# A change to a kernel

A Trainium2 kernel in raw Bass. Each change is traced through the code before it is run; then its result is given, and at the end why.

## The inputs

From the reference program:

~~~python
kernel_name = 'mk_conv_preact_d2_conv_nchw64_r2_425499'
~~~

The reference program's inputs, by name, type and shape:

~~~text
x: float32 [16, 32, 128, 128]
L0_conv_att_w1: float32 [17, 32]
L0_conv_bn_gamma: float32 [17]
L0_conv_bn_beta: float32 [17]
L0_conv_att_w2: float32 [4, 17]
L0_conv_weight: float32 [4, 32, 1, 3, 3]
L0_conv_conv1_w: float32 [32, 32]
L0_conv_conv1_b: float32 [32]
L1_conv_w_hidden: float32 [192, 32]
L1_conv_w_dw: float32 [192, 1, 3, 3]
L1_conv_norm_w: float32 [64]
L1_conv_norm_b: float32 [64]
L1_conv_w_out: float32 [32, 64]
~~~

## The kernel

This version passes the check below. Parts that the changes do not touch are left out, as marked.

~~~python
from contextlib import ExitStack
from itertools import islice
import numpy as np
import concourse.bass as bass
from concourse import mybir
EPS = 1e-5
TEMPERATURE = 30.0
X_SCALE = 256.0
TINY = 1e-30
TABLES = {"tables": (("identity", 128), ("inverse", 256), ("w_out", 64)),
          "weights": (("quarter_mean", 128), ("eye", 32), ("w1", 128), ("w2", 4), ("dyn_w", 36), ("conv1", 32),
                      ("conv1_b", 1), ("gamma", 1), ("beta", 1), ("hidden_qk", 32), ("dw_qk", 9), ("hidden_v", 32),
                      ("dw_v", 9), ("norm_w", 1), ("norm_b", 1))}
def constants():
    p = np.arange(128)
    same_channel = (p[:, None] % 32 == p[None, :] % 32).astype(np.float32)
    out = {"identity": np.eye(128, dtype=np.float32), "quarter_mean": same_channel / 4}
    out["eye"] = np.tile(np.eye(32, dtype=np.float32), (4, 1))
    u, v = np.divmod(np.arange(64), 8)
    mirror = 8 * (-u % 8) + -v % 8
    real = np.flatnonzero(mirror == np.arange(64))
    pairs = np.flatnonzero(mirror > np.arange(64))
# ... lines 23 to 28 left out
        dy, dx = tap // 3, tap % 3
# ... lines 30 to 32 left out
    row, tap = np.divmod(np.arange(72), 9)
# ... lines 34 to 39 left out
    out["inverse"] = np.tile(inverse, (4, 1)).astype(np.float32)
    return out
def build(nc, t, out):
    f32, f16 = mybir.dt.float32, mybir.dt.float16
    ALU, ACT, X_AXIS = mybir.AluOpType, mybir.ActivationFunctionType, mybir.AxisListType.X
    x = t["x"]
    NB, C, H, W = x.shape
    PIX = H * W
    Q = 4
    QPIX = PIX // Q
    NCH = QPIX // 512
    WP = W + 2
    HALF = H // 2 + 2
    BAND = H // Q + 2
    WIN = 100
    LAST = 2 * NB - 1
    def dram(name, shape, dt):
        return nc.dram_tensor(name, shape, dt, kind="Internal").ap()
    x2_d = dram("x2_d", [NB, C, PIX], f32)
    xn_d = dram("xn_d", [NB, 2, C, H + 2, WP], f16)
    ctx = ExitStack()
    with ctx:
        def sb(name, cols, dt=f32, rows=128):
            return ctx.enter_context(nc.sbuf_tensor(name, [rows, cols], dt))[:, :]
        banks = [ctx.enter_context(nc.psum_tensor(f"bank{i}", [128, 512], f32))[:, :] for i in range(8)]
        def semaphore(name):
            return ctx.enter_context(nc.semaphore(name))
        def positive(value):
            return not isinstance(value, int) or value > 0
        s_small_in = semaphore("small_in")
        s_x_in = [semaphore(f"x_in{s}") for s in range(3)]
        s_x2_out = [semaphore(f"x2_out{s}") for s in range(3)]
        s_pads_stored = semaphore("pads_stored")
        s_xn_out = semaphore("xn_out")
        s_transforms_in = semaphore("transforms_in")
        s_xs_in = [semaphore(f"xs_in{s}") for s in range(2)]
        s_res_in = semaphore("res_in")
        s_out_stored = semaphore("out_stored")
        s_x_edges = semaphore("x_edges")
        s_pads_zero = semaphore("pads_zero")
        s_pool_consts = semaphore("pool_consts")
        s_win_room = semaphore("win_room")
        s_prep = semaphore("prep")
        s_prep_qk = semaphore("prep_qk")
        s_prep_v = semaphore("prep_v")
        s_qk_t = semaphore("qk_t")
        s_v_t = semaphore("v_t")
        s_hidden_hi = semaphore("hidden_hi")
        s_v_hi = semaphore("v_hi")
        s_low_qk = semaphore("low_qk")
        s_low_parts = semaphore("low_parts")
        s_taps_mm = semaphore("taps_mm")
        s_taps = semaphore("taps")
        s_g_mm = semaphore("g_mm")
        s_g_ready = semaphore("g_ready")
        s_st = {k: semaphore(f"st{k}") for k in (1, 2)}
        s_mv = semaphore("mv")
        s_mean_mm = semaphore("mean_mm")
        s_dev = semaphore("dev")
        s_dev_sq = semaphore("dev_sq")
        s_varq = semaphore("varq")
        s_var_mm = semaphore("var_mm")
        s_ve = semaphore("ve")
        s_rstd = semaphore("rstd")
        s_neg_mean = semaphore("neg_mean")
        s_centred = semaphore("centred")
        s_halo_zero = semaphore("halo_zero")
        s_shift1 = semaphore("shift1")
        s_quarter_xn = semaphore("quarter_xn")
        s_pooled_mm = semaphore("pooled_mm")
        s_pooled = semaphore("pooled")
        s_hid_mm = semaphore("hid_mm")
        s_hid = semaphore("hid")
        s_hid_relu = semaphore("hid_relu")
        s_logit_mm = semaphore("logit_mm")
        s_neg_max = semaphore("neg_max")
        s_neg_max_t = semaphore("neg_max_t")
        s_gate_exp = semaphore("gate_exp")
        s_gate_den = semaphore("gate_den")
        s_gate = semaphore("gate")
        s_chan_scale = semaphore("chan_scale")
        s_exps = semaphore("exps")
        s_exp_inv = semaphore("exp_inv")
        s_att = semaphore("att")
        s_att_mm = semaphore("att_mm")
        s_att_all = semaphore("att_all")
        s_agg = semaphore("agg")
        s_taps_w = semaphore("taps_w")
        s_conv_w = semaphore("conv_w")
        s_conv_mm = semaphore("conv_mm")
        s_x2_ready = semaphore("x2_ready")
        s_scale2 = semaphore("scale2")
        s_shift2 = semaphore("shift2")
        s_xh_ready = semaphore("xh_ready")
        s_x2n_ready = semaphore("x2n_ready")
        s_xl_ready = semaphore("xl_ready")
        s_win_ready = semaphore("win_ready")
        s_hidden_mm = semaphore("hidden_mm")
        s_h_ready = semaphore("h_ready")
        s_q_mm = semaphore("q_mm")
        s_q_copied = semaphore("q_copied")
        s_k_mm = semaphore("k_mm")
        s_prod_ready = semaphore("prod_ready")
        s_inverse_mm = semaphore("inverse_mm")
        s_y_ready = semaphore("y_ready")
        s_pixel_stats = semaphore("pixel_stats")
        s_pixel_mean = semaphore("pixel_mean")
        s_y_centred = semaphore("y_centred")
        s_var_eps = semaphore("var_eps")
        s_root = semaphore("root")
        s_y_norm = semaphore("y_norm")
        s_turned = semaphore("turned")
        s_t_copied = semaphore("t_copied")
        s_v_mm = semaphore("v_mm")
        s_gated = semaphore("gated")
        s_project_mm = semaphore("project_mm")
        s_res_done = semaphore("res_done")
        def at(ap, offset, *dims):
            return bass.AP(tensor=ap.tensor, offset=ap.offset + offset, ap=[ap.ap[0]] + [list(d) for d in dims])
        ring_banks = [banks[1], banks[3], banks[7]]
# ... lines 160 to 164 left out
        WORDS = 53200
        arena = sb("arena", WORDS)
        top = [0]
        def take(cols, dt=f32):
            words = cols if dt == f32 else (cols + 1) // 2
            a = arena[:, top[0]:top[0] + words]
            top[0] += words
            assert top[0] <= WORDS, top[0]
            return a if dt == f32 else a.bitcast(dt)
        def take_tables(name):
            pack, first = take(t[name].shape[1]), 0
            for n, cols in TABLES[name]:
                small[n] = pack[:, first:first + cols]
                first += cols
            return pack
        small = {}
        packs = {"tables": take_tables("tables")}
        ident = small["identity"]
        hidden_w = take(128, f16)
        v_w = take(9 * 64, f16)
        dw_t = take(128)
        powers = take(8)
        tiny = {n: take(c) for n, c in (("v_scale", 1), ("v_shift", 1), ("pixel_stats", 96), ("pixel_mean", 32), ("var_eps", 32), ("rstd", 32))}
        phases = top[0]
# ... lines 189 to 198 left out
        packs["weights"] = take_tables("weights")
        quarter_mean = small["quarter_mean"]
        ones_row = take(128)
        st1, st2 = take(6 * NCH), take(6 * NCH)
        tiny |= {n: take(c) for n, c in (
            ("mv", 4), ("mean", 2), ("dev", 2), ("dev_sq", 2), ("varq", 2), ("ve", 2), ("rstds", 2), ("neg_mean", 1),
            ("x2_bias0", 1), ("x2_bias1", 1), ("shift1", 1), ("scale2", 1), ("shift2", 1),
# ... lines 206 to 215 left out
        Y = take(64 * 64)
        gated = [take(512) for _ in range(2)]
        res = take(2048)
        top[0] = max(top[0], stage1_end)
        xs = [take(HALF * WP, f16) for _ in range(2)]
        G_q = take(64 * 64)
        G_k = take(64 * 64)
        win = [take(1632, f16) for _ in range(4)]
        block = ctx.enter_context(nc.Block())
        def image(b):
            return b if 0 <= b < NB else None
        def psum_of(t, r):
            return banks[r] if t == 0 else banks[(4, 5, 6, 0)[r]]
        PIECES = ((0, 0), (0, 1), (0, 2), (0, 3), (1, 3), (1, 0), (1, 1), (1, 2))
        def columns(k):
            t, r = PIECES[k]
            return slice(1024 * r + 512 * t, 1024 * r + 512 * t + 512)
        @block.sync
        def _(sp):
            def load_x(b, quarters):
                flat = x[b].rearrange("c h w -> c (h w)")
                for q in quarters:
                    first, last = max(q * (H // Q) - 1, 0), min((q + 1) * (H // Q) + 1, H)
                    at_row = first - (q * (H // Q) - 1)
                    sp.dma_start(xq[b % 3][32 * q:32 * q + 32, at_row * W:(at_row + last - first) * W],
                                 flat[:, first * W:last * W]).then_inc(s_x_in[b % 3], 16)
            def store_x2(b):
                rows = x2_d[b].rearrange("ch (r c e) -> ch r c e", r=4, c=4)
                for c in range(4):
                    sp.dma_start(rows[:, :, c, :], x2[b % 3][32 * c:32 * c + 32, :].rearrange("p (r e) -> p r e", r=4)).then_inc(
                        s_x2_out[b % 3], 16)
            def store_xn(b):
                for part, buf in ((0, xh), (1, xl)):
                    rows = xn_d[b, part, :, 1:H + 1, :].rearrange("ch (r c y) w -> ch r c (y w)", r=4, c=4)
                    for c in range(4):
                        sp.dma_start(rows[:, :, c, :], buf[32 * c:32 * c + 32, :].rearrange("p (r e) -> p r e", r=4)).then_inc(
                            s_xn_out, 16)
            def load_transforms():
                for buf, name in ((spectra, "spectra"), (row_mask, "row_mask"), (tap_rows, "tap_rows")):
                    rows, cols = t[name].shape
                    sp.dma_start(buf[0:rows, 0:cols], t[name]).then_inc(s_transforms_in, 16)
            def load_xs(b, half):
                for g in range(4):
                    src = xn_d[b, g % 2, :, half * (H // 2):half * (H // 2) + HALF, :].rearrange("c h w -> c (h w)")
                    sp.dma_start(xs[half][32 * g:32 * g + 32, :], src).then_inc(s_xs_in[half], 16)
            for name, pack in packs.items():
                sp.dma_start(pack, t[name]).then_inc(s_small_in, 16)
            sp.wait_ge(s_x_edges, 6)
            load_x(0, range(Q))
            load_transforms()
            images = xn_d.rearrange("b g c h w -> (b g c) h w").rearrange("(p e) h w -> p e h w", p=128)
            sp.wait_ge(s_pads_zero, 2)
            for row in (0, H + 1):
                sp.dma_start(images[:, :, row, :], xh[:, 0:NB // 2 * WP].rearrange("p (e w) -> p e w", w=WP)).then_inc(s_pads_stored, 16)
            for b in range(-1, NB + 2):
                older, prev, later = image(b - 2), image(b - 1), image(b + 2)
                if later is not None:
                    if b > 0:
                        sp.wait_ge(s_conv_mm, NCH * b)
                    load_x(later, (0, 1))
                if prev is not None:
                    sp.wait_ge(s_x2_ready, NCH * b)
                    store_x2(prev)
                if later is not None:
                    load_x(later, (2, 3))
                if b == NB + 1:
                    load_xs(0, 1)
                if older is not None:
                    sp.wait_ge(s_xl_ready, 4 * (older + 1))
                    store_xn(older)
                if b == NB - 3:
                    sp.wait_ge(s_xn_out, 128 * (older + 1))
                    sp.wait_ge(s_pads_stored, 32)
                    load_xs(0, 0)
            def image_rows(base, b, half, jr, s):
                first = (half * 8 + 2 * s + jr) * 8 * W
                return base[b, :, half * (PIX // 2):(half + 1) * (PIX // 2)].rearrange(
                    "c (l r) -> c l r", l=2)[:, :, first - half * (PIX // 2):first - half * (PIX // 2) + 8 * W]
            def load_res(b, half):
                for jr in range(2):
                    for s in range(2):
                        p0 = 64 * jr + 32 * s
                        sp.dma_start(res[p0:p0 + 32, :].rearrange("p (l r) -> p l r", l=2),
                                     image_rows(x2_d, b, half, jr, s)).then_inc(s_res_in, 16)
            def store_res(b, half):
                for jr in range(2):
                    for s in range(2):
                        p0 = 64 * jr + 32 * s
                        sp.dma_start(image_rows(out.rearrange("b c h w -> b c (h w)"), b, half, jr, s),
                                     res[p0:p0 + 32, :].rearrange("p (l r) -> p l r", l=2)).then_inc(s_out_stored, 16)
            sp.wait_ge(s_xn_out, 128 * NB)
            load_res(0, 0)
            def unit_dma(u, prev, here, nxt):
                sp.wait_ge(s_v_mm, 8 * u)
                if nxt is not None:
                    load_xs(*nxt)
                sp.wait_ge(s_res_done, 4 * u)
                store_res(*prev)
                sp.wait_ge(s_out_stored, 64 * u)
                if here is not None:
                    load_res(*here)
            for b in range(NB - 1):
                unit_dma(2 * b + 1, (b, 0), (b, 1), (b + 1, 0))
                unit_dma(2 * b + 2, (b, 1), (b + 1, 0), (b + 1, 1))
            unit_dma(LAST, (NB - 1, 0), (NB - 1, 1), None)
            unit_dma(LAST + 1, (NB - 1, 1), None, None)
            sp.wait_ge(s_out_stored, 64 * 2 * NB)
        @block.gpsimd
        def _(pool):
            pool.memset(powers, -0.5).then_inc(s_pool_consts, 1)
            pool.memset(ones_row, 1.0).then_inc(s_pool_consts, 1)
            for s in range(3):
                pool.memset(xq[s][0:32, 0:W], 0.0).then_inc(s_x_edges, 1)
                pool.wait_ge(s_x_edges, 2 * s + 1)
                pool.memset(xq[s][96:128, (BAND - 1) * W:BAND * W], 0.0).then_inc(s_x_edges, 1)
                pool.wait_ge(s_x_edges, 2 * s + 2)
            pool.wait_ge(s_prep_v, 1)
            pool.memset(xh.bitcast(f32), 0.0).then_inc(s_pads_zero, 1)
            pool.memset(xl.bitcast(f32), 0.0).then_inc(s_pads_zero, 1)
            for s in range(4):
                pool.memset(win[s][:, 16 * WIN:1632].bitcast(f32), 0.0).then_inc(s_win_room, 1)
            pool.wait_ge(s_pool_consts, 2)
            pool.wait_ge(s_pads_zero, 2)
            pool.wait_ge(s_win_room, 4)
            for b in range(-1, NB + 1):
                pool.wait_ge(s_ve, b + 2)
                pool.tensor_tensor(tiny["rstds"], tiny["ve"], powers[:, 0:2], ALU.pow).then_inc(s_rstd, 1)
                pool.wait_ge(s_rstd, b + 2)
                if b + 1 < NB:
                    pool.wait_ge(s_centred, 4 * (b + 1) + 1)
                    pool.memset(xq[(b + 1) % 3][0:32, 0:W], 0.0).then_inc(s_halo_zero, 1)
                    pool.wait_ge(s_halo_zero, 2 * (b + 1) + 1)
                    pool.wait_ge(s_centred, 4 * (b + 1) + 4)
                    pool.memset(xq[(b + 1) % 3][96:128, (BAND - 1) * W:BAND * W], 0.0).then_inc(s_halo_zero, 1)
                    pool.wait_ge(s_halo_zero, 2 * (b + 2))
            def roots(u):
                for p in range(8):
                    pool.wait_ge(s_var_eps, 8 * u + p + 1)
                    slot = slice(8 * (p % 4), 8 * (p % 4) + 8)
                    pool.tensor_tensor(tiny["rstd"][:, slot], tiny["var_eps"][:, slot], powers, ALU.pow).then_inc(s_root, 1)
                    pool.wait_ge(s_root, 8 * u + p + 1)
            for u in range(2 * NB):
                roots(u)
        @block.tensor
        def _(pe):
# ... lines 361 to 373 left out
            for i, chans in enumerate((dw_t[0:9, 64:128], dw_t[0:9, 0:64])):
                pe.matmul(taps_banks[i][0:96, :].rearrange("p (m c) -> p m c", m=8), tap_rows[0:9, 0:96],
                          chans.unsqueeze(1).broadcast_to([9, 8, 64]), start=True, stop=True).then_inc(s_taps_mm, 1)
            def beside(b, step):
                turn, after = b + 2, image(b + 1)
# ... lines 379 to 398 left out
            TAPS = ((0, 1), (0, 0), (0, 2), (1, 0), (1, 2), (2, 0), (2, 2), (1, 1), (2, 1))
# ... lines 400 to 421 left out
            def transform_step(step):
                for m in range(16 * step // 18, 16 * (step + 1) // 18):
# ... lines 424 to 427 left out
                    pe.matmul(banks[m % 4], spectra[0:96, 128 * (m % 8):128 * (m % 8) + 128], taps[m // 8][0:96, :],
                              start=True, stop=True).then_inc(s_g_mm, 1)
            pe.wait_ge(s_low_parts, 1)
            for b in range(-1, NB):
# ... lines 432 to 441 left out
            def hidden_group(u, g, ring):
                if g % 4 == 0:
                    pe.wait_ge(s_win_ready, 8 * u + g // 4 + 1)
                if g in (1, 2) and positive(16 * u):
                    pe.wait_ge(s_y_ready, 16 * u - (3, 1)[g - 1])
                if len(ring) == 4 and g == 1:
                    pe.wait_ge(s_x2_ready, NCH * NB)
                if positive(32 * u + g + 1 - len(ring)):
                    pe.wait_ge(s_h_ready, 32 * u + g + 1 - len(ring))
                w = win[g // 4 % 4]
                for i in range(4):
                    first = (4 * (g % 4) + i) * WIN
                    for low, high in ((0, 64), (64, WIN)):
                        mm = pe.matmul(ring[g % len(ring)][low:high, 128 * i:128 * i + 128], w[:, first + low:first + high], hidden_w,
                                       start=True, stop=True)
                mm.then_inc(s_hidden_mm, 1)
            def v_chunk(u, half, k, jr, groups, between):
                chunk = 2 * k + jr
                if chunk == 0:
                    pe.wait_ge(s_prod_ready, 16 * (u + 1))
                if chunk == 1:
                    pe.wait_ge(s_y_ready, 16 * (u + 1) - 2)
                if chunk == 2:
                    pe.wait_ge(s_q_copied, 8 * (u + 1))
                if chunk > 2:
                    pe.wait_ge(s_gated, 8 * u + chunk - 2)
                for tap in range(9):
                    dy, dx = tap // 3, tap % 3
                    for s in range(2):
                        row = 8 * (2 * s + jr) + dy
                        mm = pe.matmul(v_banks[chunk % 3][64 * s:64 * s + 64, :], v_w[:, 64 * tap:64 * tap + 64],
                                       at(xs[half], row * WP + 32 * k + dx, [32 * WP, 2], [WP, 8], [1, 32]),
                                       start=tap == 0, stop=tap == 8)
                    if (tap + 1) * groups // 9 > tap * groups // 9:
                        between()
                mm.then_inc(s_v_mm, 1)
            def turn(u, k, jr):
                pe.wait_ge(s_y_norm, 8 * u + 2 * k + jr + 1)
                if k + jr > 0:
                    pe.wait_ge(s_t_copied, 8 * u + 2 * k + jr)
                for i in range(4):
                    tr = pe.transpose(t_bank[:, 128 * i:128 * i + 128],
                                      at(Y, 8 * k + 4 * jr + i, [32, 128]), ident)
                tr.then_inc(s_turned, 1)
            def project(u, k):
                if k > 0:
                    pe.wait_ge(s_res_done, 4 * u + k)
                for jr in range(2):
                    pe.wait_ge(s_gated, 8 * u + 2 * k + jr + 1)
                    mm = pe.matmul(f_bank[64 * jr:64 * jr + 64, :], small["w_out"], gated[jr], start=True, stop=True)
                mm.then_inc(s_project_mm, 1)
            def front(u, half, tail):
                groups = iter(range(32 if u is not None else 0))
                def hidden(n=1):
                    for g in islice(groups, n):
                        hidden_group(u, g, banks[0:4] if tail is None else ring_banks)
                if tail is None:
                    hidden(8)
                    beside(NB, 5)
                    hidden(8)
                    beside(NB, 7)
                    hidden(16)
                    return
                v_half = 1 - half
                hidden(3)
                for k in range(4):
                    v_chunk(tail, v_half, k, 1, (5, 5, 4, 3)[k], hidden)
                    if k > 0:
                        project(tail, k - 1)
                    turn(tail, k, 0)
                    if k < 3:
                        v_chunk(tail, v_half, k + 1, 0, (5, 4, 3)[k], hidden)
                    if k < 3 or u is None:
                        turn(tail, k, 1)
            def spectral(u, half, tail):
                def q_octet(m):
                    if positive(8 * u + m):
                        pe.wait_ge(s_q_copied, 8 * u + m)
                    for quad in range(2):
                        for part in range(2):
                            for c in range(4):
                                ch, first = 8 * m + 4 * quad + c, 256 * quad + 128 * part
                                mm = pe.matmul(q_bank[32 * c:32 * c + 32, first:first + 128],
                                               G_q[0:WIN, 64 * ch + 32 * part:64 * ch + 32 * part + 32],
                                               hwin[0:WIN, 128 * ch:128 * ch + 128], start=True, stop=True)
                    mm.then_inc(s_q_mm, 1)
                def k_octet(m):
                    if positive(16 * u + 2 * m - 2):
                        pe.wait_ge(s_prod_ready, 16 * u + 2 * m - 2)
                    if m == 1 and tail is not None:
                        pe.wait_ge(s_gated, 8 * u - 1)
                    for quad in range(2):
                        for part in range(2):
                            for c in range(4):
                                ch, first = 8 * m + 4 * quad + c, 256 * quad + 128 * part
                                mm = pe.matmul(k_banks[m % 2][32 * c:32 * c + 32, first:first + 128],
                                               G_k[0:WIN, 64 * ch + 32 * part:64 * ch + 32 * part + 32],
                                               hwin[0:WIN, 128 * (64 + ch):128 * (64 + ch) + 128], start=True, stop=True)
                    mm.then_inc(s_k_mm, 1)
                def inverse(e):
                    pe.wait_ge(s_prod_ready, 16 * u + 4 * e + 4)
                    if positive(16 * u + 4 * e):
                        pe.wait_ge(s_y_ready, 16 * u + 4 * e)
                    if e == 0 and tail is not None:
                        pe.wait_ge(s_gated, 8 * u)
                        pe.wait_ge(s_t_copied, 8 * u)
                    for both in range(4):
                        for c in range(4):
                            for lam in range(2):
                                mm = pe.matmul(i_banks[c][64 * lam:64 * lam + 64, 256 * (e % 2):256 * (e % 2) + 256],
                                               small["inverse"][32 * c:32 * c + 32, 64 * both:64 * both + 64],
                                               at(prod[32 * c:32 * c + 32, :], 2048 * (e % 2) + 128 * both + 64 * lam, [512, 4], [1, 64]),
                                               start=both == 0, stop=both == 3)
                    mm.then_inc(s_inverse_mm, 1)
                pe.wait_ge(s_h_ready, 32 * (u + 1))
                q_octet(0)
                if tail is not None:
                    turn(tail, 3, 1)
                for m in range(8):
                    k_octet(m)
                    if m < 7:
                        q_octet(m + 1)
                    if m == 1 and tail is not None:
                        project(tail, 3)
                    if m in (2, 4):
                        inverse(m // 2 - 1)
                inverse(2)
                inverse(3)
                v_chunk(u, half, 0, 0, 0, None)
            front(0, 0, None)
            spectral(0, 0, None)
            for b in range(NB - 1):
                for half in (1, 0):
                    u = 2 * b + 2 - half
                    front(u, half, u - 1)
                    spectral(u, half, u - 1)
            front(LAST, 1, LAST - 1)
            spectral(LAST, 1, LAST - 1)
            front(None, 0, LAST)
            project(LAST, 3)
        @block.scalar
        def _(act):
# ... lines 584 to 590 left out
            def evacuate(b, k):
                if k == 0 and b > 2:
                    act.wait_ge(s_xl_ready, 4 * (b - 2))
                t, r = PIECES[k]
                act.wait_ge(s_conv_mm, NCH * b + (r + 1 if t == 0 else 8))
                act.activation(x2[b % 3][:, columns(k)], psum_of(t, r), ACT.Identity, bias=tiny[f"x2_bias{b % 2}"]).then_inc(s_x2_ready, 1)
            def centre_x(b, i):
# ... lines 598 to 607 left out
            def high(b, i):
                if b is not None:
# ... lines 610 to 615 left out
                    act.activation(xh.rearrange("p (h w) -> p h w", w=WP)[:, rows, 1:W + 1],
                                   x2[b % 3].rearrange("p (h w) -> p h w", w=W)[:, rows, :], ACT.Copy).then_inc(s_xh_ready, 1)
            def gate_exp(b):
                if b is not None:
                    act.wait_ge(s_pooled, b + 1)
                    act.activation(tiny["gate_exp"], tiny["pooled"], ACT.Exp, scale=-1.0).then_inc(s_gate_exp, 1)
# ... lines 622 to 676 left out
            def front(u, tail):
                groups = iter(range(32 if u is not None else 0))
                def some(n):
                    for g in islice(groups, n):
                        windows_out(u, g, banks[0:4] if tail is None else ring_banks)
                if tail is None:
                    some(16)
                    norm(NB - 1, 0)
                    norm(NB - 1, 1)
                    some(8)
                    high(NB - 1, 0)
                    some(8)
                    high(NB - 1, 1)
                    act.wait_ge(s_xl_ready, 4 * (NB - 1))
                    return
                for p, groups_before in enumerate((8, 5, 5, 4, 4, 3, 3)):
                    some(groups_before)
                    turned_out(tail, p // 2, p % 2)
                if u is None:
                    turned_out(tail, 3, 1)
            def spectral(u, tail):
                for m in range(8):
                    act.wait_ge(s_q_mm, 8 * u + m + 1)
                    if positive(16 * u + 2 * m - 2):
                        act.wait_ge(s_prod_ready, 16 * u + 2 * m - 2)
                    act.activation(q_sb[m % 2], q_bank, ACT.Copy).then_inc(s_q_copied, 1)
                    if m == 0 and tail is not None:
                        turned_out(tail, 3, 1)
                    if m in (3, 5):
                        inverse_out(u, m // 2 - 1)
                inverse_out(u, 2)
                inverse_out(u, 3)
# ... lines 709 to 728 left out
        def _(dve):
            T = tiny
# ... lines 731 to 777 left out
            def mask_taps(i):
                dve.wait_ge(s_taps_mm, i + 1)
                dve.tensor_tensor(taps[i][0:96, :], taps_banks[i][0:96, :], row_mask[0:96, :], ALU.mult).then_inc(s_taps, 1)
# ... lines 781 to 786 left out
            def second_stats(b, pieces):
                if b is not None:
                    for k in pieces:
                        dve.wait_ge(s_x2_ready, NCH * b + k + 1)
                        dve.bn_stats(st2[:, 6 * k:6 * k + 6], x2[b % 3][:, columns(k)]).then_inc(s_st[2], 1)
            def low(b, i):
                if b is not None:
                    dve.wait_ge(s_xh_ready, 2 * b + 1 + i // 2)
                    rows = slice(8 * i, 8 * i + 8)
                    padded = lambda a: a.rearrange("p (h w) -> p h w", w=WP)[:, rows, 1:W + 1]
                    dve.tensor_tensor(padded(xl), x2[b % 3].rearrange("p (h w) -> p h w", w=W)[:, rows, :], padded(xh),
                                      ALU.subtract).then_inc(s_xl_ready, 1)
            def aggregate(turn, prev, after):
                if prev is not None:
                    dve.wait_ge(s_st[2], NCH * (prev + 1))
                    last = dve.bn_aggr(T["mv"][:, 0:2], st2)
                if after is not None:
                    dve.wait_ge(s_st[1], NCH * (after + 1))
                    last = dve.bn_aggr(T["mv"][:, 2:4], st1)
                last.then_inc(s_mv, 1)
                dve.wait_ge(s_mv, turn)
# ... lines 808 to 818 left out
            def variance_eps(turn):
                dve.wait_ge(s_var_mm, turn)
                dve.tensor_scalar(T["ve"], stats_bank[:, 2:4], EPS, None, ALU.add).then_inc(s_ve, 1)
# ... lines 822 to 912 left out
                low(NB - 2, i)
            Y4 = Y.rearrange("p (s c j) -> p s c j", s=2, j=32)
            over = lambda a: a.rearrange("p (s j) -> p s j", s=2).unsqueeze(2).broadcast_to([128, 2, 64, 4])
            def window(u, half, r, b=None):
                if positive(32 * u + 4 * (r - 3)):
                    dve.wait_ge(s_hidden_mm, 32 * u + 4 * (r - 3))
                if r == 0:
                    dve.wait_ge(s_xs_in[half], 64 * (b + 1))
                dve.tensor_copy(win[r % 4][:, 0:16 * WIN].rearrange("p (j y x) -> p j y x", y=10, x=10),
                                     at(xs[half], 8 * r * WP, [8, 16], [WP, 10], [1, 10])).then_inc(s_win_ready, 1)
            def pixel_stats(u, p):
                if p == 0:
                    dve.wait_ge(s_y_ready, 16 * (u + 1))
                for s in range(2):
                    for j in range(0, 4, 2):
                        first = 24 * (p % 4) + 12 * s + 3 * j
                        ins = dve.bn_stats(T["pixel_stats"][:, first:first + 6], at(Y, 2048 * s + 4 * p + j, [32, 64], [1, 2]))
                ins.then_inc(s_pixel_stats, 1)
            def variance(u, p):
                dve.wait_ge(s_pixel_stats, 8 * u + p + 1)
                slot = slice(8 * (p % 4), 8 * (p % 4) + 8)
                dve.tensor_scalar(T["var_eps"][:, slot], at(T["pixel_stats"], 24 * (p % 4) + 2, [3, 8]), 1.0 / 64, EPS, ALU.mult,
                                  ALU.add).then_inc(s_var_eps, 1)
                dve.tensor_copy(T["pixel_mean"][:, slot], at(T["pixel_stats"], 24 * (p % 4) + 1, [3, 8])).then_inc(s_pixel_mean, 1)
            def centre(u, p):
                piece = Y4[:, :, :, 4 * p:4 * p + 4]
                dve.wait_ge(s_pixel_mean, 8 * u + p + 1)
                dve.tensor_tensor(piece, piece, over(T["pixel_mean"][:, 8 * (p % 4):8 * (p % 4) + 8]), ALU.subtract).then_inc(s_y_centred, 1)
            def scale(u, p):
                piece = Y4[:, :, :, 4 * p:4 * p + 4]
                dve.wait_ge(s_root, 8 * u + p + 1)
                dve.wait_ge(s_y_centred, 8 * u + p + 1)
                slot = slice(8 * (p % 4), 8 * (p % 4) + 8)
                dve.tensor_tensor(piece, piece, over(T["rstd"][:, slot]), ALU.mult).then_inc(s_y_norm, 1)
            def gate(u, k, jr):
                dve.wait_ge(s_t_copied, 8 * u + 2 * k + jr + 1)
                dve.wait_ge(s_v_mm, 8 * u + 2 * k + jr + 1)
                dve.tensor_tensor(gated[jr], gated[jr], v_banks[(2 * k + jr) % 3], ALU.mult).then_inc(s_gated, 1)
            def residual(u, k):
                dve.wait_ge(s_project_mm, 4 * u + k + 1)
                if k == 0:
                    dve.wait_ge(s_res_in, 64 * (u + 1))
                piece = at(res, 32 * k, [1024, 2], [W, 8], [1, 32])
                dve.tensor_tensor(piece, banks[6].rearrange("p (l r w) -> p l r w", l=2, r=8), piece, ALU.add).then_inc(s_res_done, 1)
            def front(u, half, tail):
                rows = iter(range(4, 8) if u is not None else ())
                def windows(n=1):
                    for r in islice(rows, n):
                        window(u, half, r)
                if tail is None:
                    second_stats(NB - 1, range(4, NCH))
                    aggregate(NB + 2, NB - 1, None)
                    windows(1)
                    quarter_variance(NB + 2, None)
                    variance_eps(NB + 2)
                    shifts(NB + 2, NB - 1, None)
                    windows(3)
                    for i in range(4):
                        low(NB - 1, i)
                    return
                for p in range(3):
                    pixel_stats(tail, p)
                    variance(tail, p)
                    if p == 1:
                        centre(tail, 0)
                scale(tail, 0)
                centre(tail, 1)
                scale(tail, 1)
                windows()
                for p in range(8):
                    if p < 5:
                        pixel_stats(tail, p + 3)
                        variance(tail, p + 3)
                    if p > 0:
                        windows()
                    if p < 7 or u is None:
                        gate(tail, p // 2, p % 2)
                    if p < 6:
                        centre(tail, p + 2)
                        scale(tail, p + 2)
                    if p in (2, 4, 6):
                        residual(tail, p // 2 - 1)
            def spectral(u, tail, nxt):
                for n in range(16):
                    m, quad = n // 2, n % 2
                    if quad == 0:
                        dve.wait_ge(s_q_copied, 8 * u + m + 1)
                        dve.wait_ge(s_k_mm, 8 * u + m + 1)
                        if positive(4 * u + m // 2 - 1):
                            dve.wait_ge(s_inverse_mm, 4 * u + m // 2 - 1)
                    first = 1024 * (m % 4) + 512 * quad
                    dve.tensor_tensor(prod[:, first:first + 512].rearrange("p (a b x) -> p a b x", a=2, b=2),
                                      at(k_banks[m % 2], 256 * quad, [128, 2], [0, 2], [1, 128]),
                                      at(q_sb[m % 2], 256 * quad, [0, 2], [128, 2], [1, 128]), ALU.mult).then_inc(s_prod_ready, 1)
                    if n == 1 and tail is not None:
                        gate(tail, 3, 1)
                    if n == 3 and tail is not None:
                        residual(tail, 3)
                    if nxt is not None and n in (8, 10, 11, 13):
                        window(nxt[0], nxt[1], (8, 10, 11, 13).index(n), nxt[2])
            dve.wait_ge(s_win_room, 4)
            for r in range(4):
                window(0, 0, r, 0)
            front(0, 0, None)
            spectral(0, None, (1, 1, 0))
            for b in range(NB - 1):
                for half in (1, 0):
                    u = 2 * b + 2 - half
                    front(u, half, u - 1)
                    spectral(u, u - 1, (u + 1, 1 - half, b + 1))
            front(LAST, 1, LAST - 1)
            spectral(LAST, LAST - 1, None)
            front(None, 0, LAST)
            residual(LAST, 3)
def kernel(**inputs):
    import concourse.bacc as bacc
    from concourse.bass_utils import run_bass_kernel_spmd
    a = {n: np.asarray(v) for n, v in inputs.items()}
    def padded(v, rows):
        return np.pad(v, ((0, rows - v.shape[0]), (0, 0)))
    def column(v):
        return v.reshape(-1, 1)
    hidden, dw = a["L1_conv_w_hidden"], a["L1_conv_w_dw"].reshape(192, 9)
# ... lines 1036 to 1038 left out
    arrays = {
# ... lines 1040 to 1042 left out
        "dyn_w": np.tile(dyn.transpose(1, 0, 2, 3).reshape(32, 36), (4, 1)),
        "conv1": np.tile(a["L0_conv_conv1_w"].T, (4, 1)),
        "conv1_b": np.tile(column(a["L0_conv_conv1_b"]), (4, 1)),
# ... lines 1046 to 1048 left out
        "hidden_v": np.tile(hidden[128:], (2, 1)), "dw_v": np.tile(dw[128:], (2, 1)),
        "norm_w": np.tile(column(a["L1_conv_norm_w"]), (2, 1)), "norm_b": np.tile(column(a["L1_conv_norm_b"]), (2, 1)),
# ... lines 1051 to 1057 left out
    t = {n: nc.dram_tensor(f"{n}_in", v.shape, mybir.dt.from_np(v.dtype), kind="ExternalInput").ap() for n, v in arrays.items()}
    out = nc.dram_tensor("out", a["x"].shape, mybir.dt.float32, kind="ExternalOutput").ap()
# ... lines 1060 to 1063 left out
~~~

## The check

Each version is built for the chip and then run in the instruction-level simulator with its race detector on. The run must end, and the outputs must be finite and agree with the reference within bounds. A version can fail by a data race, a semaphore race, a deadlock, NaN or inf, wrong values, a read of memory that it has not written, or a refusal by the build. The simulator fills memory that was never written with NaN and refuses most reads of bytes that still belong to an earlier tile.

## Change 1, to the kernel above

~~~diff
--- before.py
+++ after.py
@@ -72,7 +72,7 @@
         s_pads_stored = semaphore("pads_stored")
         s_xn_out = semaphore("xn_out")
         s_transforms_in = semaphore("transforms_in")
-        s_xs_in = [semaphore(f"xs_in{s}") for s in range(2)]
+        s_xs_in = [semaphore(f"xs_in{s}") for s in range(3)]
         s_res_in = semaphore("res_in")
         s_out_stored = semaphore("out_stored")
         s_x_edges = semaphore("x_edges")
@@ -182,7 +182,6 @@
         ident = small["identity"]
         hidden_w = take(128, f16)
         v_w = take(9 * 64, f16)
-        dw_t = take(128)
         powers = take(8)
         tiny = {n: take(c) for n, c in (("v_scale", 1), ("v_shift", 1), ("pixel_stats", 96), ("pixel_mean", 32), ("var_eps", 32), ("rstd", 32))}
         phases = top[0]
@@ -199,6 +198,7 @@
         packs["weights"] = take_tables("weights")
         quarter_mean = small["quarter_mean"]
         ones_row = take(128)
+        dw_t = take(128)
         st1, st2 = take(6 * NCH), take(6 * NCH)
         tiny |= {n: take(c) for n, c in (
             ("mv", 4), ("mean", 2), ("dev", 2), ("dev_sq", 2), ("varq", 2), ("ve", 2), ("rstds", 2), ("neg_mean", 1),
@@ -216,11 +216,12 @@
         Y = take(64 * 64)
         gated = [take(512) for _ in range(2)]
         res = take(2048)
+        xs_late = take(HALF * WP, f16)
         top[0] = max(top[0], stage1_end)
-        xs = [take(HALF * WP, f16) for _ in range(2)]
+        xs = [take(HALF * WP, f16) for _ in range(2)] + [xs_late]
         G_q = take(64 * 64)
         G_k = take(64 * 64)
-        win = [take(1632, f16) for _ in range(4)]
+        win = [take(1632, f16) for _ in range(3)]
         block = ctx.enter_context(nc.Block())
         def image(b):
             return b if 0 <= b < NB else None
@@ -254,10 +255,13 @@
                 for buf, name in ((spectra, "spectra"), (row_mask, "row_mask"), (tap_rows, "tap_rows")):
                     rows, cols = t[name].shape
                     sp.dma_start(buf[0:rows, 0:cols], t[name]).then_inc(s_transforms_in, 16)
-            def load_xs(b, half):
+            def load_xs(u, paced=True):
+                b, half = divmod(u, 2)
                 for g in range(4):
                     src = xn_d[b, g % 2, :, half * (H // 2):half * (H // 2) + HALF, :].rearrange("c h w -> c (h w)")
-                    sp.dma_start(xs[half][32 * g:32 * g + 32, :], src).then_inc(s_xs_in[half], 16)
+                    sp.dma_start(xs[u % 3][32 * g:32 * g + 32, :], src).then_inc(s_xs_in[u % 3], 16)
+                    if paced:
+                        sp.wait_ge(s_xs_in[u % 3], 64 * (u // 3) + 16 * (g + 1))
             for name, pack in packs.items():
                 sp.dma_start(pack, t[name]).then_inc(s_small_in, 16)
             sp.wait_ge(s_x_edges, 6)
@@ -279,46 +283,44 @@
                 if later is not None:
                     load_x(later, (2, 3))
                 if b == NB + 1:
-                    load_xs(0, 1)
+                    load_xs(1, paced=False)
                 if older is not None:
                     sp.wait_ge(s_xl_ready, 4 * (older + 1))
                     store_xn(older)
                 if b == NB - 3:
                     sp.wait_ge(s_xn_out, 128 * (older + 1))
                     sp.wait_ge(s_pads_stored, 32)
-                    load_xs(0, 0)
+                    load_xs(0, paced=False)
             def image_rows(base, b, half, jr, s):
                 first = (half * 8 + 2 * s + jr) * 8 * W
                 return base[b, :, half * (PIX // 2):(half + 1) * (PIX // 2)].rearrange(
                     "c (l r) -> c l r", l=2)[:, :, first - half * (PIX // 2):first - half * (PIX // 2) + 8 * W]
-            def load_res(b, half):
-                for jr in range(2):
-                    for s in range(2):
-                        p0 = 64 * jr + 32 * s
-                        sp.dma_start(res[p0:p0 + 32, :].rearrange("p (l r) -> p l r", l=2),
-                                     image_rows(x2_d, b, half, jr, s)).then_inc(s_res_in, 16)
-            def store_res(b, half):
-                for jr in range(2):
-                    for s in range(2):
-                        p0 = 64 * jr + 32 * s
-                        sp.dma_start(image_rows(out.rearrange("b c h w -> b c (h w)"), b, half, jr, s),
-                                     res[p0:p0 + 32, :].rearrange("p (l r) -> p l r", l=2)).then_inc(s_out_stored, 16)
+            def load_res(u, pair):
+                for s in range(2):
+                    p0 = 64 * pair + 32 * s
+                    sp.dma_start(res[p0:p0 + 32, :].rearrange("p (l r) -> p l r", l=2),
+                                 image_rows(x2_d, u // 2, u % 2, pair, s)).then_inc(s_res_in, 16)
+            def store_res(u):
+                y = out.rearrange("b c h w -> b c (h w)")
+                sp.wait_ge(s_res_done, 4 * (u + 1))
+                for part in range(4):
+                    pair, s = divmod(part, 2)
+                    sp.dma_start(image_rows(y, u // 2, u % 2, pair, s),
+                                 res[32 * part:32 * part + 32, :].rearrange("p (l r) -> p l r", l=2)).then_inc(s_out_stored, 16)
+                    sp.wait_ge(s_out_stored, 64 * u + 16 * (part + 1))
             sp.wait_ge(s_xn_out, 128 * NB)
             load_res(0, 0)
-            def unit_dma(u, prev, here, nxt):
-                sp.wait_ge(s_v_mm, 8 * u)
-                if nxt is not None:
-                    load_xs(*nxt)
-                sp.wait_ge(s_res_done, 4 * u)
-                store_res(*prev)
-                sp.wait_ge(s_out_stored, 64 * u)
-                if here is not None:
-                    load_res(*here)
-            for b in range(NB - 1):
-                unit_dma(2 * b + 1, (b, 0), (b, 1), (b + 1, 0))
-                unit_dma(2 * b + 2, (b, 1), (b + 1, 0), (b + 1, 1))
-            unit_dma(LAST, (NB - 1, 0), (NB - 1, 1), None)
-            unit_dma(LAST + 1, (NB - 1, 1), None, None)
+            load_res(0, 1)
+            for u in range(1, LAST + 1):
+                if u < LAST:
+                    sp.wait_ge(s_hidden_mm, 32 * u + 1)
+                    load_xs(u + 1)
+                store_res(u - 1)
+                sp.wait_ge(s_inverse_mm, 4 * u + 3)
+                load_res(u, 0)
+                sp.wait_ge(s_res_in, 64 * u + 32)
+                load_res(u, 1)
+            store_res(LAST)
             sp.wait_ge(s_out_stored, 64 * 2 * NB)
         @block.gpsimd
         def _(pool):
@@ -332,11 +334,11 @@
             pool.wait_ge(s_prep_v, 1)
             pool.memset(xh.bitcast(f32), 0.0).then_inc(s_pads_zero, 1)
             pool.memset(xl.bitcast(f32), 0.0).then_inc(s_pads_zero, 1)
-            for s in range(4):
+            for s in range(3):
                 pool.memset(win[s][:, 16 * WIN:1632].bitcast(f32), 0.0).then_inc(s_win_room, 1)
             pool.wait_ge(s_pool_consts, 2)
             pool.wait_ge(s_pads_zero, 2)
-            pool.wait_ge(s_win_room, 4)
+            pool.wait_ge(s_win_room, 3)
             for b in range(-1, NB + 1):
                 pool.wait_ge(s_ve, b + 2)
                 pool.tensor_tensor(tiny["rstds"], tiny["ve"], powers[:, 0:2], ALU.pow).then_inc(s_rstd, 1)
@@ -448,14 +450,14 @@
                     pe.wait_ge(s_x2_ready, NCH * NB)
                 if positive(32 * u + g + 1 - len(ring)):
                     pe.wait_ge(s_h_ready, 32 * u + g + 1 - len(ring))
-                w = win[g // 4 % 4]
+                w = win[(8 * u + g // 4) % 3]
                 for i in range(4):
                     first = (4 * (g % 4) + i) * WIN
                     for low, high in ((0, 64), (64, WIN)):
                         mm = pe.matmul(ring[g % len(ring)][low:high, 128 * i:128 * i + 128], w[:, first + low:first + high], hidden_w,
                                        start=True, stop=True)
                 mm.then_inc(s_hidden_mm, 1)
-            def v_chunk(u, half, k, jr, groups, between):
+            def v_chunk(u, k, jr, groups, between):
                 chunk = 2 * k + jr
                 if chunk == 0:
                     pe.wait_ge(s_prod_ready, 16 * (u + 1))
@@ -470,7 +472,7 @@
                     for s in range(2):
                         row = 8 * (2 * s + jr) + dy
                         mm = pe.matmul(v_banks[chunk % 3][64 * s:64 * s + 64, :], v_w[:, 64 * tap:64 * tap + 64],
-                                       at(xs[half], row * WP + 32 * k + dx, [32 * WP, 2], [WP, 8], [1, 32]),
+                                       at(xs[u % 3], row * WP + 32 * k + dx, [32 * WP, 2], [WP, 8], [1, 32]),
                                        start=tap == 0, stop=tap == 8)
                     if (tap + 1) * groups // 9 > tap * groups // 9:
                         between()
@@ -490,7 +492,7 @@
                     pe.wait_ge(s_gated, 8 * u + 2 * k + jr + 1)
                     mm = pe.matmul(f_bank[64 * jr:64 * jr + 64, :], small["w_out"], gated[jr], start=True, stop=True)
                 mm.then_inc(s_project_mm, 1)
-            def front(u, half, tail):
+            def front(u, tail):
                 groups = iter(range(32 if u is not None else 0))
                 def hidden(n=1):
                     for g in islice(groups, n):
@@ -502,18 +504,17 @@
                     beside(NB, 7)
                     hidden(16)
                     return
-                v_half = 1 - half
                 hidden(3)
                 for k in range(4):
-                    v_chunk(tail, v_half, k, 1, (5, 5, 4, 3)[k], hidden)
+                    v_chunk(tail, k, 1, (5, 5, 4, 3)[k], hidden)
                     if k > 0:
                         project(tail, k - 1)
                     turn(tail, k, 0)
                     if k < 3:
-                        v_chunk(tail, v_half, k + 1, 0, (5, 4, 3)[k], hidden)
+                        v_chunk(tail, k + 1, 0, (5, 4, 3)[k], hidden)
                     if k < 3 or u is None:
                         turn(tail, k, 1)
-            def spectral(u, half, tail):
+            def spectral(u, tail):
                 def q_octet(m):
                     if positive(8 * u + m):
                         pe.wait_ge(s_q_copied, 8 * u + m)
@@ -540,8 +541,8 @@
                     mm.then_inc(s_k_mm, 1)
                 def inverse(e):
                     pe.wait_ge(s_prod_ready, 16 * u + 4 * e + 4)
-                    if positive(16 * u + 4 * e):
-                        pe.wait_ge(s_y_ready, 16 * u + 4 * e)
+                    if positive(16 * u + 4 * e - 4):
+                        pe.wait_ge(s_y_ready, 16 * u + 4 * e - 4)
                     if e == 0 and tail is not None:
                         pe.wait_ge(s_gated, 8 * u)
                         pe.wait_ge(s_t_copied, 8 * u)
@@ -567,17 +568,13 @@
                         inverse(m // 2 - 1)
                 inverse(2)
                 inverse(3)
-                v_chunk(u, half, 0, 0, 0, None)
-            front(0, 0, None)
-            spectral(0, 0, None)
-            for b in range(NB - 1):
-                for half in (1, 0):
-                    u = 2 * b + 2 - half
-                    front(u, half, u - 1)
-                    spectral(u, half, u - 1)
-            front(LAST, 1, LAST - 1)
-            spectral(LAST, 1, LAST - 1)
-            front(None, 0, LAST)
+                v_chunk(u, 0, 0, 0, None)
+            front(0, None)
+            spectral(0, None)
+            for u in range(1, LAST + 1):
+                front(u, u - 1)
+                spectral(u, u - 1)
+            front(None, LAST)
             project(LAST, 3)
         @block.scalar
         def _(act):
@@ -913,13 +910,13 @@
                 low(NB - 2, i)
             Y4 = Y.rearrange("p (s c j) -> p s c j", s=2, j=32)
             over = lambda a: a.rearrange("p (s j) -> p s j", s=2).unsqueeze(2).broadcast_to([128, 2, 64, 4])
-            def window(u, half, r, b=None):
-                if positive(32 * u + 4 * (r - 3)):
-                    dve.wait_ge(s_hidden_mm, 32 * u + 4 * (r - 3))
+            def window(u, r):
+                if positive(32 * u + 4 * (r - 2)):
+                    dve.wait_ge(s_hidden_mm, 32 * u + 4 * (r - 2))
                 if r == 0:
-                    dve.wait_ge(s_xs_in[half], 64 * (b + 1))
-                dve.tensor_copy(win[r % 4][:, 0:16 * WIN].rearrange("p (j y x) -> p j y x", y=10, x=10),
-                                     at(xs[half], 8 * r * WP, [8, 16], [WP, 10], [1, 10])).then_inc(s_win_ready, 1)
+                    dve.wait_ge(s_xs_in[u % 3], 64 * (u // 3 + 1))
+                dve.tensor_copy(win[(8 * u + r) % 3][:, 0:16 * WIN].rearrange("p (j y x) -> p j y x", y=10, x=10),
+                                     at(xs[u % 3], 8 * r * WP, [8, 16], [WP, 10], [1, 10])).then_inc(s_win_ready, 1)
             def pixel_stats(u, p):
                 if p == 0:
                     dve.wait_ge(s_y_ready, 16 * (u + 1))
@@ -954,11 +951,11 @@
                     dve.wait_ge(s_res_in, 64 * (u + 1))
                 piece = at(res, 32 * k, [1024, 2], [W, 8], [1, 32])
                 dve.tensor_tensor(piece, banks[6].rearrange("p (l r w) -> p l r w", l=2, r=8), piece, ALU.add).then_inc(s_res_done, 1)
-            def front(u, half, tail):
-                rows = iter(range(4, 8) if u is not None else ())
+            def front(u, tail):
+                rows = iter(range(3, 8) if u is not None else ())
                 def windows(n=1):
                     for r in islice(rows, n):
-                        window(u, half, r)
+                        window(u, r)
                 if tail is None:
                     second_stats(NB - 1, range(4, NCH))
                     aggregate(NB + 2, NB - 1, None)
@@ -966,7 +963,7 @@
                     quarter_variance(NB + 2, None)
                     variance_eps(NB + 2)
                     shifts(NB + 2, NB - 1, None)
-                    windows(3)
+                    windows(4)
                     for i in range(4):
                         low(NB - 1, i)
                     return
@@ -975,6 +972,7 @@
                     variance(tail, p)
                     if p == 1:
                         centre(tail, 0)
+                windows()
                 scale(tail, 0)
                 centre(tail, 1)
                 scale(tail, 1)
@@ -992,7 +990,7 @@
                         scale(tail, p + 2)
                     if p in (2, 4, 6):
                         residual(tail, p // 2 - 1)
-            def spectral(u, tail, nxt):
+            def spectral(u, tail):
                 for n in range(16):
                     m, quad = n // 2, n % 2
                     if quad == 0:
@@ -1008,21 +1006,17 @@
                         gate(tail, 3, 1)
                     if n == 3 and tail is not None:
                         residual(tail, 3)
-                    if nxt is not None and n in (8, 10, 11, 13):
-                        window(nxt[0], nxt[1], (8, 10, 11, 13).index(n), nxt[2])
-            dve.wait_ge(s_win_room, 4)
-            for r in range(4):
-                window(0, 0, r, 0)
-            front(0, 0, None)
-            spectral(0, None, (1, 1, 0))
-            for b in range(NB - 1):
-                for half in (1, 0):
-                    u = 2 * b + 2 - half
-                    front(u, half, u - 1)
-                    spectral(u, u - 1, (u + 1, 1 - half, b + 1))
-            front(LAST, 1, LAST - 1)
-            spectral(LAST, LAST - 1, None)
-            front(None, 0, LAST)
+                    if u < LAST and n in (8, 10, 12):
+                        window(u + 1, n // 2 - 4)
+            dve.wait_ge(s_win_room, 3)
+            for r in range(3):
+                window(0, r)
+            front(0, None)
+            spectral(0, None)
+            for u in range(1, LAST + 1):
+                front(u, u - 1)
+                spectral(u, u - 1)
+            front(None, LAST)
             residual(LAST, 3)
 def kernel(**inputs):
     import concourse.bacc as bacc
~~~

### Trace

1. Hunks, in order.
 - `s_xs_in` has three semaphores instead of two.
 - `dw_t` leaves the resident area and is taken after `ones_row`, inside the stage-1 area.
 - `xs_late` (`HALF * WP` f16) follows `res` in the second phase and becomes `xs[2]`; `win` has 3 buffers.
 - `load_xs(u, paced)` uses slot `u % 3`, with a wait per DMA.
 - `load_res` and `store_res` are split and paced, and the sync loop runs over `u`, gated by `s_hidden_mm` and `s_inverse_mm`.
 - Pool and vector wait for `s_win_room` 3.
 - `hidden_group` and `window` use slot `(8 * u + r) % 3`; `v_chunk` reads `xs[u % 3]`.
 - `inverse(e)` waits `s_y_ready` at `16 * u + 4 * e - 4` instead of `16 * u + 4 * e`.
 - Vector: `rows` starts at 3, `windows(4)`, one more `windows()` before `scale(tail, 0)`, three windows in `spectral` at n = 8, 10, 12.

2. Space. NCH = 8 by `PIECES`, so PIX = 16384, and H = W = 128 by the column spans; HALF * WP = 66 * 130 = 8580 f16 = 4290 words. Resident: 448 + 64 + 288 + 8 + 194 = 1002 words. After the phases: 8580 + 8192 + 3 * 816 = 19220. That leaves 32978 for the phase. From visible indexing, `hwin` 16384, `prod` 4096, two `q_sb` 1024, `Y` 4096, `gated` 1024, `res` 2048, `xs_late` 4290 give 32962. In bytes the total is 53184 * 4 = 212736 of 212800. Some takes are left out, so this is an estimate. Stage 1 was at most 53200 - 21166 = 32034 and grows by 128, which fits. No refusal shows.

3. Is `xs_late` written over live stage-1 bytes? `load_xs(2)` is first issued after `sp.wait_ge(s_xn_out, 128 * NB)` and `sp.wait_ge(s_hidden_mm, 33)`. The former follows the last `low`, the latter follows the stage-1 matmuls on PE, whose matmuls complete in program order. `dw_t` is read visibly only by the two taps matmuls, long before. The layout lines and the `s_x2_out` waits are left out; nothing visible is violated.

4. Does slot `xs[(u + 1) % 3]` have live readers? Its former tenant is unit u - 2. PE reads it in `v_chunk(u - 2, ...)`, the last of which is in `front(u - 1)`, before hidden group 0 of u, whose completion gives 32u + 1. Vector's windows of u - 2 precede that through `s_win_ready`. For u = 3, the load of unit 4 goes to slot 1, and unit 1 is finished. Pacing: unit 3 waits 64 + 16, ..., 128 on slot 0, which follows 64 from unit 0. `window(3, 0)` waits 128. `sp.wait_ge(s_hidden_mm, 32 * u + 1)` closes it.

5. `res`. Before unit 0, four DMAs give `s_res_in` 64. In loop u, `store_res(u - 1)` waits 4u residuals and stores with waits 64(u-1)+16 through 64u, so the reads have ended before `load_res(u, 0)` writes. Then 64u + 32 is exactly pair 0, and residual(u, 0) waits 64(u + 1). Partitions `32 * part` and `64 * pair + 32 * s` match. At LAST the last store waits 64 * 2 * NB. Ordered.

6. Can the sync loop deadlock? In loop u it waits for residual(u - 1, 3), at n = 3 of vector's `spectral(u)`; the xs load needed at n = 8 was issued earlier in that loop. `s_inverse_mm` 4u + 3 needs products through n = 11, whose windows use that same load. No cycle.

7. Windows. Window index w = 8u + r overwrites w - 3, whose groups end at 4(w - 2) = 32u + 4(r - 2), the new wait. First unit: r = 3 needs 4 groups, which need window 0. PE's second `hidden(8)` needs windows 2 and 3, both issued before `quarter_variance`. r = 7 needs 20 groups; group 19 needs `s_h_ready` 16, met by `some(16)` before `norm`. `beside` is left out in part. Middle unit: the added `windows()` needs group 3, which runs inside `v_chunk(tail, 0, 1)` and needs no `scale`. r = 5 needs group 11, inside chunk 2; r = 6 needs group 15, inside chunk 3, behind gate 1 at p = 0; r = 7 needs group 19, in chunk 4, behind gate 2 at p = 1. The iterator gives 3..7 and is spent at p = 3. No cycle, and the last unit issues no window beyond it.

8. `inverse`. It writes `i_banks[c][..., 256 * (e % 2):256 * (e % 2) + 256]`: each bank holds both halves. The new wait `16 * u + 4 * e - 4` covers evacuation of e - 2, so no bytes are overwritten early. But is the scalar engine still reading e - 1 out of the other half of the same bank? The Trainium skill's PSUM page says that a TensorE write and a ScalarE read in one bank and quadrant at one time collide even at disjoint columns, and that the hardware does not arbitrate.

9. Trace each e. e = 1: issued after `q_octet(5)`, which waits `s_q_copied` 8u + 5, the copy m = 4; on the scalar queue that comes after `inverse_out(u, 0)` at m = 3. Ordered anyway. e = 2: after `q_octet(7)`, waiting 8u + 7, the copy m = 6, after `inverse_out(u, 1)` at m = 5. Ordered. e = 0 of the next unit: hidden group 2 waited `s_y_ready` 16u - 1 and `turn` follows later scalar work; ordered in substance, since `s_t_copied` 8u is produced by later scalar instructions.

10. e = 3: `inverse(2)` and `inverse(3)` are adjacent on PE. `inverse(3)` waits `s_prod_ready` 16u + 16 and `s_y_ready` 16u + 8. The products need `s_k_mm` and `s_inverse_mm` 4u + 2, and n = 14 needs q copy 8, none of which needs `inverse_out(u, 2)`. The scalar engine runs `inverse_out(u, 2)` after `inverse_mm` 4u + 3, just when PE starts `inverse(3)` in the same four banks. The removed wait of 16u + 12 was the one that closed this. Its first occurrence is u = 0. `inverse_out` and the `i_banks` list are partly left out, but the output of e = 2 lies in those banks by the printed matmul, and all 128 partitions are written, so the quadrants coincide.

11. Ranking. Rotation of `xs`, `win` and `res` is ordered, and the values are right. The one open place is `inverse(3)` against the evacuation of `inverse(2)`: same bank, same quadrants, PE writing and another engine reading, with no wait between. A bank conflict in unit 0 is the forecast; the remaining doubt is in the unprinted `inverse_out`.

Verdict before the run: it fails with a data race (chance of passing: 30 in 100).

### Result

The version failed with a data race.

~~~text
PsumBankConflict: PSUM bank conflict (core 0): Activation READ(bank3) and the earlier PE WRITE(bank3) both use PSUM bank 3, partitions 0-31, and nothing orders them: the earlier instruction is PE instruction #5354 and engine Activation is only synchronized with PE instructions through #5345.
Prior Instruction I-7694 :  PE Matmult out=[dt.float32@bank3_set+256:[[512, 64], [1, 256]]] in=[dt.float32@arena_set+20586:[[53200, 32], [512, 4], [1, 64]], dt.float32@arena_set+192:[[53200, 32], [1, 64]]] start_tensor_calc=False stop_tensor_calc=False tile_size=(32, 64) tile_position=(0, 0) 
Current Instruction I-37496 : ACT Activation wait:S[inverse_mm]>=3 out=[dt.float32@arena_set+23530:[[53200, 128], [128, 4], [2048, 2], [1, 32]]] in=[dt.float32@bank3_set:[[512, 128], [1, 256]], 0, 1, 0] func=ActivationFunctionType.Copy  update:S[y_ready]++1
~~~

## Trying a fix

Step 10 found it. `inverse_mm>=3` marks the Activation evacuation of e = 2 in unit 0, reading bank3 columns 0 to 255; PE #5354, writing `bank3_set+256`, is `inverse(3)`. Its loosened `s_y_ready` wait asks 8; one repair is to ask 12 before this write.

~~~diff
--- before.py
+++ after.py
@@ -542,6 +542,6 @@
                 def inverse(e):
                     pe.wait_ge(s_prod_ready, 16 * u + 4 * e + 4)
-                    if positive(16 * u + 4 * e - 4):
-                        pe.wait_ge(s_y_ready, 16 * u + 4 * e - 4)
+                    if positive(16 * u + 4 * e):
+                        pe.wait_ge(s_y_ready, 16 * u + 4 * e)
                     if e == 0 and tail is not None:
                         pe.wait_ge(s_gated, 8 * u)
~~~

Before `inverse(3)` PE now waits for `s_y_ready` 16u + 12, so the evacuation of e = 2 has left the shared banks. That evacuation needs only `s_inverse_mm` 4u + 3, already given, so no cycle appears. Space is unchanged, and the slot rotations keep their counts. The remaining risk is a fault in unit 1 or later that this stop hid, such as `xs_late` over stage-1 bytes; the traced orderings make it small. Chance of passing: 88 in 100.

The patched version passed the check.

The pass confirms that restoring `s_y_ready` at `16 * u + 4 * e` removes the conflict and that no later fault was hidden; the patched version was not run on a chip. The patch cures the fault and gives up only the overlap of `inverse(3)` with the evacuation of e = 2, since by step 9 the earlier evacuations were already ordered. "That evacuation needs only `s_inverse_mm` 4u + 3" guesses at the left-out `inverse_out`; the message shows that wait for unit 0 alone.

## Why change 1 failed

The deciding rule comes from the Trainium skill's PSUM page: two engines in one bank and quadrant need an order even at disjoint columns. Before the change, the wait at `16 * u + 4 * e` supplied it, four evacuations for each earlier e. The page measures a hardware error and wrong read data on trn2, so a run on the chip would be harmed whenever the two overlap; this kernel was not run there.

The trace in hindsight. The forecast held, and by the right cause. Step 8 asked the deciding question and step 10 found the pair and the lost wait. Step 10 rested on the partly left-out `inverse_out` and `i_banks`; the message settles both for the pair it names. Steps 2 and 3 leaned on unprinted layout lines; the patched version passes with the same layout, so space and the `xs_late` placement raised no objection. The same pass supports steps 4 to 7 on `xs`, `res` and window order.

To carry over. When a wait before a PSUM write is relaxed because the write goes to the other half of a bank, check that no other engine can still be reading or writing that bank in the same quadrants: order is owed per bank and quadrant, not per column. Test the back-to-back calls first, since other waits may cover the spaced ones.
